# A change to a kernel

A Trainium2 kernel in raw Bass. Each change is traced through the code before it is run; then its result is given, and at the end why.

## The inputs

From the reference program:

~~~python
kernel_name = 'mk_recurrent_d2_jaxref_r8_09fd78'
~~~

The reference program's inputs, by name, type and shape:

~~~text
L0_attn_x: float32 [8, 256, 256]
L0_attn_Wq: float32 [256, 256]
L0_attn_Wk: float32 [256, 64]
L0_attn_Wv: float32 [256, 64]
L0_attn_Wo: float32 [256, 256]
L0_ffn_norm_w: float32 [256]
L0_ffn_gate_w: float32 [16, 256]
L0_ffn_gate_b: float32 [16]
L0_ffn_w1: float32 [16, 512, 256]
L0_ffn_b1: float32 [16, 512]
L0_ffn_w2: float32 [16, 256, 256]
L0_ffn_b2: float32 [16, 256]
L1_attn_wq: float32 [256, 256]
L1_attn_wk: float32 [256, 256]
L1_attn_wv: float32 [256, 256]
L1_attn_wo: float32 [256, 256]
L1_ffn_wq_gate: int32 [704, 256]
L1_ffn_s_gate: float32 [704]
L1_ffn_wq_up: int32 [704, 256]
L1_ffn_s_up: float32 [704]
L1_ffn_wq_down: int32 [256, 704]
L1_ffn_s_down: float32 [256]
~~~

## The kernel

This version passes the check below. Parts that the changes do not touch are left out, as marked.

~~~python
from contextlib import ExitStack
import numpy as np
import concourse.bass as bass
from concourse import mybir
ALU = mybir.AluOpType
ACT = mybir.ActivationFunctionType
AX = mybir.AxisListType
F32 = mybir.dt.float32
F32R = mybir.dt.float32r
BF16 = mybir.dt.bfloat16
I32 = mybir.dt.int32
U32 = mybir.dt.uint32
P = 128
B, T, D = 8, 256, 256
QT = T // P
KC = D // P
NT = B * QT
H0, G0, HD0 = 32, 8, 8
H1, HD1 = 16, 16
E, TOPK, I = 16, 4, 256
BLOCKS = NT * TOPK + E - 1
BPB = 12
HID = 704
HC = (HID + P - 1) // P
ROWS = [min(P, HID - c * P) for c in range(HC)]
EPS = 1e-5
BIG = float(2.0 ** 100)
ALPHA, LIMIT = 1.702, 7.0
NOT_A_LOGIT = -3.0e38
CHOSEN = 3.0e38
def build(nc, a, out):
    tokens = nc.dram_tensor("expert_tokens", [BLOCKS * P, 1], U32).ap()
    t_rows = nc.dram_tensor("normed_rows", [NT * P, D], F32).ap()
    y_rows = nc.dram_tensor("expert_rows", [BLOCKS * P, D], F32).ap()
    s_rows = nc.dram_tensor("attention_rows", [(NT + QT) * P, D], F32).ap()
    with ExitStack() as ctx:
        def sb(name, shape, dt=F32):
            return ctx.enter_context(nc.sbuf_tensor(name, shape, dt))
# ... lines 39 to 55 left out
        m["bank"] = [ctx.enter_context(nc.psum_tensor(f"bank{i}", [P, 512], F32)) for i in range(8)]
# ... lines 57 to 59 left out
def sems(nc, ctx, names):
    return {n: ctx.enter_context(nc.semaphore(n)) for n in names}
# ... lines 62 to 64 left out
    def then(self, ins):
        self.n += 1
        ins.then_inc(self.sem, 1)
        return ins
    def wait(self):
        self.eng.wait_ge(self.sem, self.base + self.n)
    def link(self, ins):
        self.then(ins)
        self.wait()
RSQRT_STEPS = 14
# ... lines 75 to 77 left out
    for _ in range(4):
# ... lines 79 to 81 left out
def route(nc, a, m, tokens, t_rows):
    x, mr, bank = m["x"], m["mean_rstd"], m["bank"]
    CH = 4
    with ExitStack() as ctx:
        def sb(name, shape, dt=F32):
            return ctx.enter_context(nc.sbuf_tensor(name, shape, dt))
# ... lines 88 to 120 left out
        before = sb("before", [P, P], BF16)
# ... lines 122 to 164 left out
        def _(pool):
            pool.memset(zeros[:], 0).then_inc(s["pool_set"], 1)
        @block.tensor
        def _(pe):
            pe.wait_ge(s["consts_in"], 16 * CONSTS)
            with pe.Fori(0, B) as b:
                pe.wait_ge(s["t_made"], 1 + QT * b + QT)
                for k in range(KC):
                    for i in range(QT):
                        ins = pe.transpose(bank[0][:, (k * QT + i) * P:(k * QT + i + 1) * P],
                                           t[:, i, k * P:(k + 1) * P], m["ident"][:])
                ins.then_inc(s["t_turned"], 1)
                pe.wait_ge(s["t_cols"], 1 + b + 1)
                pe.wait_ge(s["logits"], 1 + b)
                for i in range(QT):
                    for k in range(KC):
                        ins = pe.matmul(bank[1][:, i * E:(i + 1) * E], tT[:, k, i * P:(i + 1) * P],
                                        gate_w[:, k, :], start=(k == 0), stop=(k == KC - 1))
                ins.then_inc(s["logit_psum"], 1)
            pe.wait_ge(s["mask_bf"], 1)
            pe.matmul(bank[2][:, 0:NT * E], before[:], mk_bf[:].rearrange("p n e -> p (n e)"), start=True, stop=True)
            pe.matmul(bank[3][:, 0:NT * E], ones[:], mk_bf[:].rearrange("p n e -> p (n e)"),
                      start=True, stop=True).then_inc(s["counted"], 1)
        @block.scalar
        def _(act):
            with act.Fori(0, B) as b:
                act.wait_ge(s["t_turned"], 1 + b + 1)
                act.activation(tT[:].rearrange("p k t -> p (k t)"), bank[0][:], ACT.Copy).then_inc(s["t_cols"], 1)
            act.wait_ge(s["exp_in"], 1)
            act.activation(ex[:], ex[:], ACT.Exp).then_inc(s["exp_out"], 1)
# ... lines 195 to 283 left out
CONSTS = 13
def weave(attention, other, steps):
    tick, attending, beside = 0, True, True
    while attending or beside:
        if attending:
            attending = next(attention, "end") != "end"
        for _ in range(steps.get(tick, 0) if attending else 1):
            beside = beside and next(other, "end") != "end"
        tick += 1
def batches(eng, batch):
    batch(0, 0, 0, 0)
    with eng.Fori(1, B - 1) as b:
        batch(b, b * BPB - BPB, b * (BPB // 2) - BPB // 2, BPB)
    done = (B - 2) * BPB
    batch(B - 1, done, done // 2, BLOCKS - done)
def layer0(nc, a, m, tokens, t_rows, y_rows, s_rows):
    x, mr, bank = m["x"], m["mean_rstd"], m["bank"]
    S, C, MISC, HB, TB, YB = bank[0:2], bank[2:4], bank[4], bank[5], bank[6], bank[7]
    RING = bank[0:4]
    HJ = H0 // 4
    QKV = D + 2 * G0 * HD0
    ROT = D + G0 * HD0
    ROW_FILLS, KEY_FILLS = 3 * HJ, 3 * G0
    EXPERTS_AT = {1: 1, 2: 3, 3: 4, 33: 4, 66: 1, 67: 2, 68: 2, 69: 2,
                  **{t: 1 for t in range(10, 33, 2)}, **{t: 1 for t in range(35, 66, 2)}}
    with ExitStack() as ctx:
        def sb(name, shape, dt=F32):
            return ctx.enter_context(nc.sbuf_tensor(name, shape, dt))
        counts = ("xn_made xn_turned xn_cols qkv_psum rot v_made stacked q_turned q_cols k_turned k_cols "
                          "row_scores row_max max_turned max_rows shift_even shift_odd key_scores probs ctx_psum ctx_out "
                          "ctx_turned ctx_norm norm_steps s_psum s_made s_stored "
                          "picked rows_turned rows_cols hidden gate_in lin_in tanh_done lin_scaled mid acted "
                          "act_turned act_cols y_psum y_made y_stored").split()
# ... lines 317 to 326 left out
        xnT = sb("xnT", [P, KC, T])
        t1 = sb("rot_a", [P, ROT])
        t2 = sb("rot_b", [P, ROT])
        qT = sb("qT", [P, HJ, T], F32R)
        kT = sb("kT", [P, 2, 4, T], F32R)
# ... lines 332 to 369 left out
            def batch(b, first, pairs, blocks):
                def attention():
                    def send_shift(g):
                        sp.wait_ge(s["key_scores"], 1 + KEY_FILLS * b + 3 * max(g - 1, 0))
                        if g == 0:
                            sp.wait_ge(s["max_rows"], 1 + 2 * b + 2)
                        sp.dma_start(m["shift"][0:1, g % 2, :, :].bitcast(F32),
                                     nmaxT[4 * g:4 * g + 4, :].bitcast(F32)).then_inc(shift_in[g % 2], 16)
                    for _ in range(33):
                        yield
                    send_shift(0)
                    send_shift(1)
                    yield
                    for g in range(G0):
                        if 1 <= g < G0 - 1:
                            send_shift(g + 1)
                        for _ in range(4):
                            yield
                    for _ in range(4):
                        yield
                    sp.wait_ge(s["s_made"], 1 + b + 1)
                    sp.dma_start(s_rows.rearrange("(n p) d -> p n d", p=P)[:, bass.ds(b * QT, QT), :],
                                 s_sb[:]).then_inc(s["s_stored"], 16)
                    yield
                def experts():
                    yield
                    for k in range(blocks + 1 if blocks else 0):
                        if k < blocks:
                            yield
                        if k >= 1:
                            yield
                        if k < blocks:
                            yield
                        if k >= 1:
                            sp.wait_ge(s["y_made"], 1 + first + k)
                            sp.dma_start(y_rows[bass.ds((first + k - 1) * P, P), :], y[:]).then_inc(s["y_stored"], 16)
                            yield
                weave(attention(), experts(), EXPERTS_AT)
# ... lines 408 to 431 left out
            def batch(first, pairs, blocks, ahead):
                for k in range(blocks):
                    if k + 2 < blocks + ahead:
                        pool.wait_ge(s["rows_turned"], 1 + (first + k) + 1)
                        pool.wait_ge(gathered[k % 2], 16 * (pairs + k // 2 + 1))
                        gather(first + k + 2, k % 2)
# ... lines 438 to 693 left out
        def _(dve):
            V = nc.vector
# ... lines 696 to 711 left out
            STEPS = 5 * QT + 4
# ... lines 713 to 833 left out
                weave(attention(), experts(), EXPERTS_AT)
                assert c.n == STEPS, c.n
            batches(dve, batch)
def layer1(nc, a, m, y_rows, s_rows, out):
    x, mr, bank = m["x"], m["mean_rstd"], m["bank"]
    S, C, MISC, HB, TB, YB = bank[0:2], bank[2:4], bank[4], bank[5], bank[6], bank[7]
    PAIRS, GROUPS = H1 // 2, H1 // 4
    HEAD_AT = 20
    FFN_AT = {4: 1, 5: 1, 6: 1, 12: 1, 18: 1, 24: 1, 26: 1, 27: 1, 38: 1}
    ROW_FILLS, KEY_FILLS = GROUPS + PAIRS, 3 * GROUPS
    CHOICES = QT * TOPK
    with ExitStack() as ctx:
        def sb(name, shape, dt=F32):
            return ctx.enter_context(nc.sbuf_tensor(name, shape, dt))
        counts = ("s_in picked1 head_steps steps1 f_made f_tanh x_made xn_made1 xn_turned1 xn_cols1 qk_psum v_psum "
                          "v_cols stacked1 q_turned1 q_cols1 k_turned1 k_low k_high row_scores1 row_max1 max_turned1 "
                          "max_rows1 shift_even1 shift_odd1 key_scores1 probs1 ctx_psum1 ctx_out1 ctx_turned1 ctx_norm1 "
                          "cx_turned cx_cols s_psum1 s_made1 "
                          "hid_psum hid_tanh hid_mid hid_made down_psum down_made out_tanh out_mid out_made stored").split()
        s = sems(nc, ctx, ["attn_in", "ffn_in", "prep", "rows_in1"] + counts)
        shift_in = [s["shift_even1"], s["shift_odd1"]]
        w_qkv = sb("w_qkv1", [P, KC, 3 * D])
        w_o = sb("w_o1", [P, KC, D])
        raw = sb("raw", [P, KC, HID], I32)
        w_gate = sb("w_gate1", [P, KC, HID])
        w_up = sb("w_up1", [P, KC, HID])
        w_down = sb("w_down1", [P, HC, D])
        s_gate = sb("s_gate", [P, HC])
        s_up = sb("s_up", [P, HC])
        s_both = sb("s_both", [P, HC])
        s_down = sb("s_down", [P, D])
        s0 = sb("s0", [P, QT, D])
# ... lines 866 to 876 left out
        xnT = sb("xnT1", [P, KC, T])
        qs = sb("qs1", [P, QT, 4 * D])
        ks = sb("ks1", [P, QT, 4 * D])
        qT = sb("qT1", [P, PAIRS, T], F32R)
        kT = sb("kT1", [P, PAIRS, 2, T], F32R)
# ... lines 882 to 888 left out
        cx = sb("cx1", [P, QT, D])
        cxT = sb("cxT1", [P, KC, T])
        s1 = sb("s1", [P, QT, D])
        htanh = sb("htanh", [P, T])
        hmid = sb("hmid", [P, T])
        hid = sb("hid", [P, 2, T])
        down = sb("down", [P, QT, D])
# ... lines 896 to 899 left out
        def _(sp):
            for name in counts:
                sp.sem_inc(s[name], 1)
            sp.dma_start(w_qkv[:], a["wqkv1"].rearrange("(c p) n -> p c n", p=P)).then_inc(s["attn_in"], 16)
            sp.dma_start(w_o[:], a["wo1"].rearrange("(c p) n -> p c n", p=P)).then_inc(s["attn_in"], 16)
            full = HID // P
            for name, dst in (("s_gate", s_gate), ("s_up", s_up)):
                sp.dma_start(dst[:, 0:full], a[name]).then_inc(s["ffn_in"], 16)
                sp.dma_start(dst[0:ROWS[-1], full:], a[name + "_rest"]).then_inc(s["ffn_in"], 16)
            sp.dma_start(s_down[:], a["s_down"].partition_broadcast(P)).then_inc(s["ffn_in"], 16)
            sp.dma_start(raw[:], a["w_gate"].rearrange("(c p) n -> p c n", p=P)).then_inc(s["ffn_in"], 16)
            sp.wait_ge(s["prep"], 3)
            sp.dma_start(raw[:], a["w_up"].rearrange("(c p) n -> p c n", p=P)).then_inc(s["ffn_in"], 16)
            sp.wait_ge(s["prep"], 4)
            rd = raw[:].rearrange("p c n -> p (c n)")
            for c in range(HC - 1):
                sp.dma_start(rd[:, c * D:(c + 1) * D], a["w_down"][c * P:(c + 1) * P, :]).then_inc(s["ffn_in"], 16)
            sp.wait_ge(s["prep"], 5)
            sp.dma_start(rd[0:ROWS[-1], 0:D], a["w_down"][(HC - 1) * P:, :]).then_inc(s["ffn_in"], 16)
            sv = s_rows.rearrange("(n p) d -> p n d", p=P)
            ov = out.rearrange("b (i p) d -> p (b i) d", p=P)
            sp.dma_start(s0[:], sv[:, 0:QT, :]).then_inc(s["s_in"], 16)
            def next_rows(b):
                sp.wait_ge(s["x_made"], 1 + QT * b + QT)
                sp.dma_start(s0[:], sv[:, bass.ds(b * QT + QT, QT), :]).then_inc(s["s_in"], 16)
            def batch(b, last):
                def attention():
                    for t in range(27):
                        if t == HEAD_AT + 2 and not last:
                            next_rows(b + 1)
                        yield
                    for g in range(GROUPS):
                        sp.wait_ge(s["key_scores1"], 1 + KEY_FILLS * b + 3 * max(g - 1, 0))
                        if g == 0:
                            sp.wait_ge(s["max_rows1"], 1 + 2 * b + 2)
                        sp.dma_start(m["shift"][0:1, g % 2, :, :].bitcast(F32),
                                     nmaxT[4 * g:4 * g + 4, :].bitcast(F32)).then_inc(shift_in[g % 2], 16)
                        for _ in range(4):
                            yield
                    for _ in range(5):
                        yield
                    sp.wait_ge(s["out_made"], 1 + QT * b + QT)
                    sp.dma_start(ov[:, bass.ds(b * QT, QT), :], dout[:]).then_inc(s["stored"], 16)
                    yield
                for _ in attention():
                    pass
            next_rows(0)
            with sp.Fori(0, B - 1) as b:
                batch(b, False)
            batch(B - 1, True)
            sp.wait_ge(s["stored"], 1 + 16 * B)
            sp.wait_ge(s["s_in"], 1 + 16 * (B + 1))
        @block.gpsimd
        def _(pool):
            pool.memset(ready[:], 0.0).then_inc(s["picked1"], 1)
            pool.wait_ge(s["picked1"], 1 + 1)
            with pool.Fori(0, B) as b:
                pool.wait_ge(s["f_made"], 1 + QT * b)
                nc.gpsimd.tensor_copy(rows_no[:], m["slots"][:, bass.ds(b * QT, QT), :].rearrange("p i k -> p (i k)")
                                      ).then_inc(s["picked1"], 1)
                pool.wait_ge(s["picked1"], 1 + 2 * b + 2)
                nc.gpsimd.tensor_tensor(ready[:, 1:2], ready[:, 0:1], ready[:, 0:1], ALU.add).then_inc(s["picked1"], 1)
                for c in range(CHOICES):
                    nc.gpsimd.indirect_dma_start(rows[:, c, :], None, y_rows,
                                                 bass.IndirectOffsetOnAxis(rows_no[:, c:c + 1], 0)).then_inc(s["rows_in1"], 16)
                pool.wait_ge(s["rows_in1"], 16 * CHOICES * (b + 1))
        @block.tensor
        def _(pe):
            pe.wait_ge(s["attn_in"], 32)
            pe.wait_ge(s["prep"], 9)
            def batch(b, last):
                def attention():
                    yield
# ... lines 973 to 997 left out
                    for f_ in range(8):
                        src = qs if f_ < 4 else ks
                        if f_ == 0:
                            pe.wait_ge(s["stacked1"], 1 + 2 * QT * b + 2 * QT)
                        if 2 <= f_ < 6:
                            pe.wait_ge(s["q_cols1"], 1 + 4 * b + f_ - 1)
                        if f_ >= 6:
                            pe.wait_ge(s["k_low"], 1 + 4 * b + f_ - 5)
                            pe.wait_ge(s["k_high"], 1 + 4 * b + f_ - 5)
                        for c in range(2):
                            for i in range(QT):
                                j = 2 * (f_ % 4) + c
                                ins = pe.transpose(S[f_ % 2][:, (c * QT + i) * P:(c * QT + i + 1) * P],
                                                   src[:, i, j * P:(j + 1) * P], m["ident"][:])
                        ins.then_inc(s["q_turned1" if f_ < 4 else "k_turned1"], 1)
                        yield
                    pe.wait_ge(s["k_low"], 1 + 4 * b + 4)
                    pe.wait_ge(s["k_high"], 1 + 4 * b + 4)
                    for f_ in range(ROW_FILLS):
                        if f_ >= 2:
                            pe.wait_ge(s["row_max1"], 1 + ROW_FILLS * b + f_ - 1)
                        o = S[f_ % 2]
                        if f_ < GROUPS:
                            for c in range(2):
                                j = 2 * f_ + c
# ... lines 1023 to 1102 left out
                    yield
                    yield
                def feed_forward():
                    for c in range(HC + 1):
                        if c < HC:
                            r = ROWS[c]
                            if c == 0:
                                pe.wait_ge(s["xn_cols1"], 1 + b + 1)
                            pe.wait_ge(s["hid_made"], 1 + HC * b + c)
                            for n, w in enumerate((w_gate, w_up)):
                                for k in range(KC):
                                    ins = pe.matmul(HB[0:r, n * T:(n + 1) * T], w[:, k, c * P:c * P + r], xnT[:, k, :],
                                                    start=(k == 0), stop=(k == KC - 1))
                            ins.then_inc(s["hid_psum"], 1)
                        if c >= 1:
                            d_ = c - 1
                            r = ROWS[d_]
                            pe.wait_ge(s["hid_made"], 1 + HC * b + d_ + 1)
                            if d_ == 0:
                                pe.wait_ge(s["down_made"], 1 + QT * b)
                            for i, o in enumerate((TB, YB)):
                                ins = pe.matmul(o[:, 0:D], hid[0:r, d_ % 2, i * P:(i + 1) * P], w_down[0:r, d_, :],
                                                start=(d_ == 0), stop=(d_ == HC - 1))
                            ins.then_inc(s["down_psum"], 1)
                        yield
                weave(attention(), feed_forward(), FFN_AT)
# ... lines 1129 to 1131 left out
        @block.scalar
        def _(act):
            def head(b):
                for i in range(QT):
                    act.wait_ge(s["f_made"], 1 + QT * b + i + 1)
                    act.activation(ft[:, i, :], f[:, i, :], ACT.Tanh, scale=0.5).then_inc(s["f_tanh"], 1)
            def batch(b, last):
                def attention():
                    yield
                    yield
                    act.wait_ge(s["xn_turned1"], 1 + b + 1)
                    act.activation(xnT[:].rearrange("p k t -> p (k t)"), MISC[:], ACT.Copy).then_inc(s["xn_cols1"], 1)
                    yield
                    act.wait_ge(s["v_psum"], 1 + b + 1)
# ... lines 1146 to 1149 left out
                    yield
                    for f_ in range(4):
                        act.wait_ge(s["q_turned1"], 1 + 4 * b + f_ + 1)
                        act.activation(qT[:, 2 * f_:2 * f_ + 2, :].rearrange("p c t -> p (c t)"), S[f_ % 2][:],
                                       ACT.Copy).then_inc(s["q_cols1"], 1)
                        yield
                    for f_ in range(4):
                        act.wait_ge(s["k_turned1"], 1 + 4 * b + f_ + 1)
                        act.activation(kT[0:64, 2 * f_:2 * f_ + 2, 0, :], S[f_ % 2][0:64, :].rearrange("p (c t) -> p c t", c=2),
                                       ACT.Copy).then_inc(s["k_low"], 1)
                        yield
                    for t in range(14, 14 + ROW_FILLS + 1):
                        if t == HEAD_AT and not last:
                            head(b + 1)
                        yield
                    def evacuate(g):
                        act.wait_ge(s["ctx_psum1"], 1 + GROUPS * b + g + 1)
                        act.wait_ge(s["ctx_turned1"], 1 + GROUPS * b + max(g - 1, 0))
                        act.activation(ctx_sb[:, g % 2, :], C[g % 2][:, 0:T], ACT.Copy).then_inc(s["ctx_out1"], 1)
                    for g in range(GROUPS):
# ... lines 1170 to 1191 left out
                    for i in range(QT):
                        act.wait_ge(s["down_made"], 1 + QT * b + i + 1)
                        act.activation(dtanh[:, i, :], down[:, i, :], ACT.Tanh, scale=0.5).then_inc(s["out_tanh"], 1)
                    yield
                def feed_forward():
                    for c in range(HC):
                        r = ROWS[c]
                        if c == 0:
                            act.wait_ge(s["prep"], 9)
                        act.wait_ge(s["hid_psum"], 1 + HC * b + c + 1)
                        act.wait_ge(s["hid_mid"], 1 + HC * b + c)
                        act.activation(htanh[0:r, :], HB[0:r, 0:T], ACT.Tanh,
                                       scale=s_gate[0:r, c:c + 1]).then_inc(s["hid_tanh"], 1)
                        yield
                    yield
                weave(attention(), feed_forward(), FFN_AT)
            head(0)
            with act.Fori(0, B - 1) as b:
                batch(b, False)
            batch(B - 1, True)
        @block.vector
        def _(dve):
            V = nc.vector
            full = HID // P
            V.memset(kT[:].rearrange("p h g t -> p (h g t)").bitcast(F32), 0.0).then_inc(s["prep"], 1)
            V.memset(v[:], 0.0).then_inc(s["prep"], 1)
            dve.wait_ge(s["ffn_in"], 16 * 6)
            V.tensor_scalar(w_gate[:], raw[:], -128.0, None, ALU.add).then_inc(s["prep"], 1)
            dve.wait_ge(s["ffn_in"], 16 * 7)
            V.tensor_scalar(w_up[:], raw[:], -128.0, None, ALU.add).then_inc(s["prep"], 1)
            rd = raw[:].rearrange("p c n -> p (c n)")
            dve.wait_ge(s["ffn_in"], 16 * (7 + full))
            V.tensor_scalar(w_down[:, 0:full, :].rearrange("p c n -> p (c n)"), rd[:, 0:full * D], -128.0, None,
                            ALU.add).then_inc(s["prep"], 1)
            dve.wait_ge(s["ffn_in"], 16 * (8 + full))
            V.tensor_scalar(w_down[0:ROWS[-1], full, :], rd[0:ROWS[-1], 0:D], -128.0, None, ALU.add).then_inc(s["prep"], 1)
            dve.wait_ge(s["prep"], 2)
            V.memset(v[:, :, :, HD1:HD1 + 1], 1.0).then_inc(s["prep"], 1)
            V.scalar_tensor_tensor(out=s_both[:, 0:full], in0=s_gate[:, 0:full], scalar=0.5, in1=s_up[:, 0:full],
                                   op0=ALU.mult, op1=ALU.mult).then_inc(s["steps1"], 1)
            V.scalar_tensor_tensor(out=s_both[0:ROWS[-1], full:], in0=s_gate[0:ROWS[-1], full:], scalar=0.5,
                                   in1=s_up[0:ROWS[-1], full:], op0=ALU.mult, op1=ALU.mult).then_inc(s["steps1"], 1)
            dve.wait_ge(s["steps1"], 1 + 2)
            V.tensor_scalar(s_gate[:, 0:full], s_gate[:, 0:full], 0.5, None, ALU.mult).then_inc(s["prep"], 1)
            V.tensor_scalar(s_gate[0:ROWS[-1], full:], s_gate[0:ROWS[-1], full:], 0.5, None, ALU.mult).then_inc(s["prep"], 1)
            BASE = 2
            HEAD = QT * (TOPK + 2 + 2) + 3 + RSQRT_STEPS
            STEPS = 2 * QT + GROUPS
            def head(b):
# ... lines 1241 to 1278 left out
                    c.then(V.bn_aggr(mv[:, :, i], stats[:, i, :]))
                c.wait()
                c.link(V.tensor_scalar(ve[:], mv[:, 1, :], EPS, None, ALU.add))
                rsqrt(nc, c, ve[:], mv[:, 1, :], w2[:])
                dve.wait_ge(s["xn_turned1"], 1 + b)
                for i in range(QT):
                    V.tensor_scalar(xn[:, i, :], xs[i], mv[:, 0, i:i + 1], mv[:, 1, i:i + 1],
                                    ALU.subtract, ALU.mult).then_inc(s["xn_made1"], 1)
                assert c.n == HEAD, c.n
            def batch(b, last):
                c = Chain(dve, s["steps1"], 1 + b * STEPS + BASE)
                xs = [x[:, bass.ds(b * QT + i, 1), :].rearrange("p o d -> p (o d)") for i in range(QT)]
                def normalise(g):
                    dve.wait_ge(s["ctx_turned1"], 1 + GROUPS * b + g + 1)
                    o = MISC[:, 0:T].rearrange("p (i j r) -> p i j r", i=QT, j=4)
                    c.link(V.reciprocal(rec[:], o[:, :, :, HD1]))
                    V.tensor_tensor(cx[:, :, 64 * g:64 * g + 64].rearrange("p i (j d) -> p i j d", j=4), o[:, :, :, 0:HD1],
                                    rec[:].unsqueeze(3).broadcast_to([P, QT, 4, HD1]), ALU.mult).then_inc(s["ctx_norm1"], 1)
                def attention():
                    coming = iter(()) if last else head(b + 1)
                    for _ in range(4):
                        yield
                    for i in range(QT):
# ... lines 1302 to 1315 left out
                    for f_ in range(4):
                        dve.wait_ge(s["k_turned1"], 1 + 4 * b + f_ + 1)
                        V.tensor_copy(kT[64:P, 2 * f_:2 * f_ + 2, 1, :],
                                      S[f_ % 2][64:P, :].rearrange("p (c t) -> p c t", c=2)).then_inc(s["k_high"], 1)
                        yield
                    for f_ in range(ROW_FILLS):
                        dve.wait_ge(s["row_scores1"], 1 + ROW_FILLS * b + f_ + 1)
                        o = S[f_ % 2]
                        if f_ < GROUPS:
                            dst, src = nmax[:, 0, 4 * f_:4 * f_ + 4], o[:].rearrange("p (g t) -> p g t", g=4)
                        else:
                            j = f_ - GROUPS
                            dst, src = nmax[:, 1, 2 * j:2 * j + 2], o[:].rearrange("p (g t) -> p g t", g=2)
                        V.tensor_reduce(dst, src, AX.X, ALU.max, negate=True).then_inc(s["row_max1"], 1)
                        if 14 + f_ in (HEAD_AT, HEAD_AT + 1, HEAD_AT + 2):
                            next(coming, None)
                        yield
                    dve.wait_ge(s["max_turned1"], 1 + b + 1)
                    for u in range(2):
                        dve.wait_ge(shift_in[u], 1 + 16 * (GROUPS // 2) * b)
                    V.tensor_copy(nmaxT[:, 0:T], MISC[0:H1, 0:T]).then_inc(s["max_rows1"], 1)
                    V.tensor_copy(nmaxT[:, T:], MISC[0:H1, P:T]).then_inc(s["max_rows1"], 1)
                    yield
# ... lines 1339 to 1347 left out
                    yield
                    yield
                    yield
                    for i, o in enumerate((TB, YB)):
                        if i == 0:
                            dve.wait_ge(s["down_psum"], 1 + HC * b + HC)
                        V.tensor_tensor(down[:, i, :], o[:, 0:D], s_down[:], ALU.mult).then_inc(s["down_made"], 1)
                    yield
                    for i in range(QT):
                        dve.wait_ge(s["out_tanh"], 1 + QT * b + i + 1)
# ... lines 1358 to 1365 left out
                    dve.wait_ge(s["stored"], 1 + 16 * b)
                    for i in range(QT):
                        V.tensor_tensor(dout[:, i, :], xs[i], dtanh[:, i, :], ALU.add).then_inc(s["out_made"], 1)
                def feed_forward():
                    for c_ in range(HC):
                        r = ROWS[c_]
                        dve.wait_ge(s["hid_tanh"], 1 + HC * b + c_ + 1)
                        V.scalar_tensor_tensor(out=hmid[0:r, :], in0=htanh[0:r, :], scalar=1.0, in1=HB[0:r, 0:T],
                                               op0=ALU.add, op1=ALU.mult).then_inc(s["hid_mid"], 1)
                        dve.wait_ge(s["hid_mid"], 1 + HC * b + c_ + 1)
                        if c_ >= 2:
                            dve.wait_ge(s["down_psum"], 1 + HC * b + c_ - 1)
                        else:
                            dve.wait_ge(s["down_psum"], 1 + HC * b)
                        V.scalar_tensor_tensor(out=hid[0:r, c_ % 2, :], in0=HB[0:r, T:2 * T], scalar=s_both[0:r, c_:c_ + 1],
                                               in1=hmid[0:r, :], op0=ALU.mult, op1=ALU.mult).then_inc(s["hid_made"], 1)
                        yield
                    yield
                weave(attention(), feed_forward(), FFN_AT)
                assert c.n == STEPS, (c.n, STEPS)
            for _ in head(0):
                pass
            with dve.Fori(0, B - 1) as b:
                batch(b, False)
            batch(B - 1, True)
def constants():
# ... lines 1392 to 1420 left out
    full = HID // P * P
# ... lines 1422 to 1438 left out
def kernel(**inputs):
# ... lines 1440 to 1443 left out
    for name, v in {**layout(inputs), **constants()}.items():
        v = np.ascontiguousarray(v)
        arrays[f"in_{name}"] = v
        a[name] = nc.dram_tensor(f"in_{name}", v.shape, mybir.dt.from_np(v.dtype), kind="ExternalInput").ap()
    out = nc.dram_tensor("out_x", [B, T, D], F32, kind="ExternalOutput").ap()
# ... lines 1449 to 1452 left out
~~~

## The check

Each version is built for the chip and then run in the instruction-level simulator with its race detector on. The run must end, and the outputs must be finite and agree with the reference within bounds. A version can fail by a data race, a semaphore race, a deadlock, NaN or inf, wrong values, a read of memory that it has not written, or a refusal by the build. The simulator fills memory that was never written with NaN and refuses most reads of bytes that still belong to an earlier tile. The race detector takes semaphore waits and drains, with what follows from them, as order. Queue order serves between TensorE's matmuls and transposes, except in the row-tile case below; on another engine it does not order a compute instruction's write after an earlier compute instruction's read, whatever the distance. It also counts as data races, when nothing orders them, two engines on one PSUM bank and 32-partition quadrant, reads included; two matmuls from different row tiles of one tiling mode into one bank and quadrant; and two Pool instructions in which different Q7 cores both read or both write the same 16 partitions, the cores being counted from each operand's start partition. A wait on an engine's compute instruction covers its earlier compute instructions. Most reads of SBUF or PSUM bytes last written under another tensor's name are refused, padding included.

## Change 1, to the kernel above

~~~diff
--- before.py
+++ after.py
@@ -834,12 +834,19 @@
                 weave(attention(), experts(), EXPERTS_AT)
                 assert c.n == STEPS, c.n
             batches(dve, batch)
+def beside(attention, head, at):
+    for tick, _ in enumerate(attention):
+        if tick in at:
+            next(head, None)
+        yield
+    assert next(head, None) is None
 def layer1(nc, a, m, y_rows, s_rows, out):
     x, mr, bank = m["x"], m["mean_rstd"], m["bank"]
-    S, C, MISC, HB, TB, YB = bank[0:2], bank[2:4], bank[4], bank[5], bank[6], bank[7]
+    S, C, MISC, HIDDEN, DOWN = bank[0:2], bank[2:4], bank[4], bank[5:7], bank[7]
+    RING = bank[0:4]
     PAIRS, GROUPS = H1 // 2, H1 // 4
-    HEAD_AT = 20
-    FFN_AT = {4: 1, 5: 1, 6: 1, 12: 1, 18: 1, 24: 1, 26: 1, 27: 1, 38: 1}
+    HEAD_AT = {28: 0, 32: 1, 35: 2, 38: 3}
+    FFN_AT = {3: 1, 4: 1, 9: 1, 20: 1, 26: 2, 43: 1, 44: 1}
     ROW_FILLS, KEY_FILLS = GROUPS + PAIRS, 3 * GROUPS
     CHOICES = QT * TOPK
     with ExitStack() as ctx:
@@ -850,7 +857,7 @@
                           "max_rows1 shift_even1 shift_odd1 key_scores1 probs1 ctx_psum1 ctx_out1 ctx_turned1 ctx_norm1 "
                           "cx_turned cx_cols s_psum1 s_made1 "
                           "hid_psum hid_tanh hid_mid hid_made down_psum down_made out_tanh out_mid out_made stored").split()
-        s = sems(nc, ctx, ["attn_in", "ffn_in", "prep", "rows_in1"] + counts)
+        s = sems(nc, ctx, ["attn_in", "ffn_in", "cleared", "cast", "scales", "rows_in1"] + counts)
         shift_in = [s["shift_even1"], s["shift_odd1"]]
         w_qkv = sb("w_qkv1", [P, KC, 3 * D])
         w_o = sb("w_o1", [P, KC, D])
@@ -889,7 +896,7 @@
         cx = sb("cx1", [P, QT, D])
         cxT = sb("cxT1", [P, KC, T])
         s1 = sb("s1", [P, QT, D])
-        htanh = sb("htanh", [P, T])
+        htanh = sb("htanh", [P, 2, T])
         hmid = sb("hmid", [P, T])
         hid = sb("hid", [P, 2, T])
         down = sb("down", [P, QT, D])
@@ -900,6 +907,9 @@
         def _(sp):
             for name in counts:
                 sp.sem_inc(s[name], 1)
+            sv = s_rows.rearrange("(n p) d -> p n d", p=P)
+            ov = out.rearrange("b (i p) d -> p (b i) d", p=P)
+            sp.dma_start(s0[:], sv[:, 0:QT, :]).then_inc(s["s_in"], 16)
             sp.dma_start(w_qkv[:], a["wqkv1"].rearrange("(c p) n -> p c n", p=P)).then_inc(s["attn_in"], 16)
             sp.dma_start(w_o[:], a["wo1"].rearrange("(c p) n -> p c n", p=P)).then_inc(s["attn_in"], 16)
             full = HID // P
@@ -908,36 +918,40 @@
                 sp.dma_start(dst[0:ROWS[-1], full:], a[name + "_rest"]).then_inc(s["ffn_in"], 16)
             sp.dma_start(s_down[:], a["s_down"].partition_broadcast(P)).then_inc(s["ffn_in"], 16)
             sp.dma_start(raw[:], a["w_gate"].rearrange("(c p) n -> p c n", p=P)).then_inc(s["ffn_in"], 16)
-            sp.wait_ge(s["prep"], 3)
+            sp.wait_ge(s["cast"], 1)
             sp.dma_start(raw[:], a["w_up"].rearrange("(c p) n -> p c n", p=P)).then_inc(s["ffn_in"], 16)
-            sp.wait_ge(s["prep"], 4)
+            sp.wait_ge(s["cast"], 2)
             rd = raw[:].rearrange("p c n -> p (c n)")
             for c in range(HC - 1):
                 sp.dma_start(rd[:, c * D:(c + 1) * D], a["w_down"][c * P:(c + 1) * P, :]).then_inc(s["ffn_in"], 16)
-            sp.wait_ge(s["prep"], 5)
+            sp.wait_ge(s["cast"], 3)
             sp.dma_start(rd[0:ROWS[-1], 0:D], a["w_down"][(HC - 1) * P:, :]).then_inc(s["ffn_in"], 16)
-            sv = s_rows.rearrange("(n p) d -> p n d", p=P)
-            ov = out.rearrange("b (i p) d -> p (b i) d", p=P)
-            sp.dma_start(s0[:], sv[:, 0:QT, :]).then_inc(s["s_in"], 16)
             def next_rows(b):
                 sp.wait_ge(s["x_made"], 1 + QT * b + QT)
                 sp.dma_start(s0[:], sv[:, bass.ds(b * QT + QT, QT), :]).then_inc(s["s_in"], 16)
             def batch(b, last):
                 def attention():
-                    for t in range(27):
-                        if t == HEAD_AT + 2 and not last:
-                            next_rows(b + 1)
-                        yield
-                    for g in range(GROUPS):
+                    def send_shift(g):
                         sp.wait_ge(s["key_scores1"], 1 + KEY_FILLS * b + 3 * max(g - 1, 0))
                         if g == 0:
                             sp.wait_ge(s["max_rows1"], 1 + 2 * b + 2)
                         sp.dma_start(m["shift"][0:1, g % 2, :, :].bitcast(F32),
                                      nmaxT[4 * g:4 * g + 4, :].bitcast(F32)).then_inc(shift_in[g % 2], 16)
+                    for _ in range(26):
+                        yield
+                    send_shift(0)
+                    send_shift(1)
+                    yield
+                    for g in range(GROUPS):
+                        if 1 <= g < GROUPS - 1:
+                            send_shift(g + 1)
                         for _ in range(4):
                             yield
-                    for _ in range(5):
-                        yield
+                    for _ in range(4):
+                        yield
+                    if not last:
+                        next_rows(b + 1)
+                    yield
                     sp.wait_ge(s["out_made"], 1 + QT * b + QT)
                     sp.dma_start(ov[:, bass.ds(b * QT, QT), :], dout[:]).then_inc(s["stored"], 16)
                     yield
@@ -953,8 +967,7 @@
         def _(pool):
             pool.memset(ready[:], 0.0).then_inc(s["picked1"], 1)
             pool.wait_ge(s["picked1"], 1 + 1)
-            with pool.Fori(0, B) as b:
-                pool.wait_ge(s["f_made"], 1 + QT * b)
+            def gather_rows(b):
                 nc.gpsimd.tensor_copy(rows_no[:], m["slots"][:, bass.ds(b * QT, QT), :].rearrange("p i k -> p (i k)")
                                       ).then_inc(s["picked1"], 1)
                 pool.wait_ge(s["picked1"], 1 + 2 * b + 2)
@@ -963,10 +976,26 @@
                     nc.gpsimd.indirect_dma_start(rows[:, c, :], None, y_rows,
                                                  bass.IndirectOffsetOnAxis(rows_no[:, c:c + 1], 0)).then_inc(s["rows_in1"], 16)
                 pool.wait_ge(s["rows_in1"], 16 * CHOICES * (b + 1))
+            gather_rows(0)
+            full = HID // P
+            pool.wait_ge(s["ffn_in"], 16 * 6)
+            nc.gpsimd.tensor_scalar(w_gate[:], raw[:], -128.0, None, ALU.add).then_inc(s["cast"], 1)
+            pool.wait_ge(s["ffn_in"], 16 * 7)
+            nc.gpsimd.tensor_scalar(w_up[:], raw[:], -128.0, None, ALU.add).then_inc(s["cast"], 1)
+            rd = raw[:].rearrange("p c n -> p (c n)")
+            pool.wait_ge(s["ffn_in"], 16 * (7 + full))
+            nc.gpsimd.tensor_scalar(w_down[:, 0:full, :].rearrange("p c n -> p (c n)"), rd[:, 0:full * D], -128.0, None,
+                                    ALU.add).then_inc(s["cast"], 1)
+            pool.wait_ge(s["ffn_in"], 16 * (8 + full))
+            nc.gpsimd.tensor_scalar(w_down[0:ROWS[-1], full, :], rd[0:ROWS[-1], 0:D], -128.0, None,
+                                    ALU.add).then_inc(s["cast"], 1)
+            with pool.Fori(1, B) as b:
+                pool.wait_ge(s["f_made"], 1 + QT * b)
+                gather_rows(b)
         @block.tensor
         def _(pe):
             pe.wait_ge(s["attn_in"], 32)
-            pe.wait_ge(s["prep"], 9)
+            pe.wait_ge(s["cleared"], 3)
             def batch(b, last):
                 def attention():
                     yield
@@ -999,24 +1028,21 @@
                         src = qs if f_ < 4 else ks
                         if f_ == 0:
                             pe.wait_ge(s["stacked1"], 1 + 2 * QT * b + 2 * QT)
-                        if 2 <= f_ < 6:
-                            pe.wait_ge(s["q_cols1"], 1 + 4 * b + f_ - 1)
-                        if f_ >= 6:
-                            pe.wait_ge(s["k_low"], 1 + 4 * b + f_ - 5)
-                            pe.wait_ge(s["k_high"], 1 + 4 * b + f_ - 5)
+                        if f_ >= 4:
+                            pe.wait_ge(s["q_cols1"], 1 + 4 * b + f_ - 3)
                         for c in range(2):
                             for i in range(QT):
                                 j = 2 * (f_ % 4) + c
-                                ins = pe.transpose(S[f_ % 2][:, (c * QT + i) * P:(c * QT + i + 1) * P],
+                                ins = pe.transpose(RING[f_ % 4][:, (c * QT + i) * P:(c * QT + i + 1) * P],
                                                    src[:, i, j * P:(j + 1) * P], m["ident"][:])
                         ins.then_inc(s["q_turned1" if f_ < 4 else "k_turned1"], 1)
                         yield
                     pe.wait_ge(s["k_low"], 1 + 4 * b + 4)
                     pe.wait_ge(s["k_high"], 1 + 4 * b + 4)
                     for f_ in range(ROW_FILLS):
-                        if f_ >= 2:
-                            pe.wait_ge(s["row_max1"], 1 + ROW_FILLS * b + f_ - 1)
-                        o = S[f_ % 2]
+                        if f_ >= 4:
+                            pe.wait_ge(s["row_max1"], 1 + ROW_FILLS * b + f_ - 3)
+                        o = RING[f_ % 4]
                         if f_ < GROUPS:
                             for c in range(2):
                                 j = 2 * f_ + c
@@ -1103,26 +1129,28 @@
                     yield
                     yield
                 def feed_forward():
-                    for c in range(HC + 1):
+                    for c in range(HC + 2):
                         if c < HC:
                             r = ROWS[c]
                             if c == 0:
                                 pe.wait_ge(s["xn_cols1"], 1 + b + 1)
-                            pe.wait_ge(s["hid_made"], 1 + HC * b + c)
+                                pe.wait_ge(s["cast"], 4)
+                            pe.wait_ge(s["hid_made"], 1 + HC * b + max(c - 1, 0))
                             for n, w in enumerate((w_gate, w_up)):
                                 for k in range(KC):
-                                    ins = pe.matmul(HB[0:r, n * T:(n + 1) * T], w[:, k, c * P:c * P + r], xnT[:, k, :],
-                                                    start=(k == 0), stop=(k == KC - 1))
+                                    ins = pe.matmul(HIDDEN[c % 2][0:r, n * T:(n + 1) * T], w[:, k, c * P:c * P + r],
+                                                    xnT[:, k, :], start=(k == 0), stop=(k == KC - 1))
                             ins.then_inc(s["hid_psum"], 1)
-                        if c >= 1:
-                            d_ = c - 1
+                        if c >= 2:
+                            d_ = c - 2
                             r = ROWS[d_]
                             pe.wait_ge(s["hid_made"], 1 + HC * b + d_ + 1)
                             if d_ == 0:
                                 pe.wait_ge(s["down_made"], 1 + QT * b)
-                            for i, o in enumerate((TB, YB)):
-                                ins = pe.matmul(o[:, 0:D], hid[0:r, d_ % 2, i * P:(i + 1) * P], w_down[0:r, d_, :],
-                                                start=(d_ == 0), stop=(d_ == HC - 1))
+                            for i in range(QT):
+                                ins = pe.matmul(DOWN[:, i * D:(i + 1) * D], hid[0:r, d_ % 2, i * P:(i + 1) * P],
+                                                w_down[0:r, d_, :], start=(d_ == 0 and i == 0),
+                                                stop=(d_ == HC - 1 and i == QT - 1), skip_group_check=True)
                             ins.then_inc(s["down_psum"], 1)
                         yield
                 weave(attention(), feed_forward(), FFN_AT)
@@ -1132,9 +1160,11 @@
         @block.scalar
         def _(act):
             def head(b):
+                yield
                 for i in range(QT):
                     act.wait_ge(s["f_made"], 1 + QT * b + i + 1)
                     act.activation(ft[:, i, :], f[:, i, :], ACT.Tanh, scale=0.5).then_inc(s["f_tanh"], 1)
+                yield
             def batch(b, last):
                 def attention():
                     yield
@@ -1150,17 +1180,15 @@
                     yield
                     for f_ in range(4):
                         act.wait_ge(s["q_turned1"], 1 + 4 * b + f_ + 1)
-                        act.activation(qT[:, 2 * f_:2 * f_ + 2, :].rearrange("p c t -> p (c t)"), S[f_ % 2][:],
+                        act.activation(qT[:, 2 * f_:2 * f_ + 2, :].rearrange("p c t -> p (c t)"), RING[f_ % 4][:],
                                        ACT.Copy).then_inc(s["q_cols1"], 1)
                         yield
                     for f_ in range(4):
                         act.wait_ge(s["k_turned1"], 1 + 4 * b + f_ + 1)
-                        act.activation(kT[0:64, 2 * f_:2 * f_ + 2, 0, :], S[f_ % 2][0:64, :].rearrange("p (c t) -> p c t", c=2),
+                        act.activation(kT[0:64, 2 * f_:2 * f_ + 2, 0, :], RING[f_ % 4][0:64, :].rearrange("p (c t) -> p c t", c=2),
                                        ACT.Copy).then_inc(s["k_low"], 1)
                         yield
-                    for t in range(14, 14 + ROW_FILLS + 1):
-                        if t == HEAD_AT and not last:
-                            head(b + 1)
+                    for _ in range(ROW_FILLS + 1):
                         yield
                     def evacuate(g):
                         act.wait_ge(s["ctx_psum1"], 1 + GROUPS * b + g + 1)
@@ -1197,44 +1225,27 @@
                     for c in range(HC):
                         r = ROWS[c]
                         if c == 0:
-                            act.wait_ge(s["prep"], 9)
+                            act.wait_ge(s["scales"], 4)
                         act.wait_ge(s["hid_psum"], 1 + HC * b + c + 1)
-                        act.wait_ge(s["hid_mid"], 1 + HC * b + c)
-                        act.activation(htanh[0:r, :], HB[0:r, 0:T], ACT.Tanh,
+                        act.wait_ge(s["hid_mid"], 1 + HC * b + max(c - 1, 0))
+                        act.activation(htanh[0:r, c % 2, :], HIDDEN[c % 2][0:r, 0:T], ACT.Tanh,
                                        scale=s_gate[0:r, c:c + 1]).then_inc(s["hid_tanh"], 1)
                         yield
                     yield
-                weave(attention(), feed_forward(), FFN_AT)
-            head(0)
+                    yield
+                weave(attention() if last else beside(attention(), head(b + 1), HEAD_AT), feed_forward(), FFN_AT)
+            for _ in head(0):
+                pass
             with act.Fori(0, B - 1) as b:
                 batch(b, False)
             batch(B - 1, True)
         @block.vector
         def _(dve):
             V = nc.vector
-            full = HID // P
-            V.memset(kT[:].rearrange("p h g t -> p (h g t)").bitcast(F32), 0.0).then_inc(s["prep"], 1)
-            V.memset(v[:], 0.0).then_inc(s["prep"], 1)
-            dve.wait_ge(s["ffn_in"], 16 * 6)
-            V.tensor_scalar(w_gate[:], raw[:], -128.0, None, ALU.add).then_inc(s["prep"], 1)
-            dve.wait_ge(s["ffn_in"], 16 * 7)
-            V.tensor_scalar(w_up[:], raw[:], -128.0, None, ALU.add).then_inc(s["prep"], 1)
-            rd = raw[:].rearrange("p c n -> p (c n)")
-            dve.wait_ge(s["ffn_in"], 16 * (7 + full))
-            V.tensor_scalar(w_down[:, 0:full, :].rearrange("p c n -> p (c n)"), rd[:, 0:full * D], -128.0, None,
-                            ALU.add).then_inc(s["prep"], 1)
-            dve.wait_ge(s["ffn_in"], 16 * (8 + full))
-            V.tensor_scalar(w_down[0:ROWS[-1], full, :], rd[0:ROWS[-1], 0:D], -128.0, None, ALU.add).then_inc(s["prep"], 1)
-            dve.wait_ge(s["prep"], 2)
-            V.memset(v[:, :, :, HD1:HD1 + 1], 1.0).then_inc(s["prep"], 1)
-            V.scalar_tensor_tensor(out=s_both[:, 0:full], in0=s_gate[:, 0:full], scalar=0.5, in1=s_up[:, 0:full],
-                                   op0=ALU.mult, op1=ALU.mult).then_inc(s["steps1"], 1)
-            V.scalar_tensor_tensor(out=s_both[0:ROWS[-1], full:], in0=s_gate[0:ROWS[-1], full:], scalar=0.5,
-                                   in1=s_up[0:ROWS[-1], full:], op0=ALU.mult, op1=ALU.mult).then_inc(s["steps1"], 1)
-            dve.wait_ge(s["steps1"], 1 + 2)
-            V.tensor_scalar(s_gate[:, 0:full], s_gate[:, 0:full], 0.5, None, ALU.mult).then_inc(s["prep"], 1)
-            V.tensor_scalar(s_gate[0:ROWS[-1], full:], s_gate[0:ROWS[-1], full:], 0.5, None, ALU.mult).then_inc(s["prep"], 1)
-            BASE = 2
+            V.memset(kT[:].rearrange("p h g t -> p (h g t)").bitcast(F32), 0.0).then_inc(s["cleared"], 1)
+            V.memset(v[:], 0.0).then_inc(s["cleared"], 1)
+            dve.wait_ge(s["cleared"], 2)
+            V.memset(v[:, :, :, HD1:HD1 + 1], 1.0).then_inc(s["cleared"], 1)
             HEAD = QT * (TOPK + 2 + 2) + 3 + RSQRT_STEPS
             STEPS = 2 * QT + GROUPS
             def head(b):
@@ -1279,6 +1290,7 @@
                     c.then(V.bn_aggr(mv[:, :, i], stats[:, i, :]))
                 c.wait()
                 c.link(V.tensor_scalar(ve[:], mv[:, 1, :], EPS, None, ALU.add))
+                yield
                 rsqrt(nc, c, ve[:], mv[:, 1, :], w2[:])
                 dve.wait_ge(s["xn_turned1"], 1 + b)
                 for i in range(QT):
@@ -1286,7 +1298,7 @@
                                     ALU.subtract, ALU.mult).then_inc(s["xn_made1"], 1)
                 assert c.n == HEAD, c.n
             def batch(b, last):
-                c = Chain(dve, s["steps1"], 1 + b * STEPS + BASE)
+                c = Chain(dve, s["steps1"], 1 + b * STEPS)
                 xs = [x[:, bass.ds(b * QT + i, 1), :].rearrange("p o d -> p (o d)") for i in range(QT)]
                 def normalise(g):
                     dve.wait_ge(s["ctx_turned1"], 1 + GROUPS * b + g + 1)
@@ -1295,7 +1307,6 @@
                     V.tensor_tensor(cx[:, :, 64 * g:64 * g + 64].rearrange("p i (j d) -> p i j d", j=4), o[:, :, :, 0:HD1],
                                     rec[:].unsqueeze(3).broadcast_to([P, QT, 4, HD1]), ALU.mult).then_inc(s["ctx_norm1"], 1)
                 def attention():
-                    coming = iter(()) if last else head(b + 1)
                     for _ in range(4):
                         yield
                     for i in range(QT):
@@ -1316,19 +1327,17 @@
                     for f_ in range(4):
                         dve.wait_ge(s["k_turned1"], 1 + 4 * b + f_ + 1)
                         V.tensor_copy(kT[64:P, 2 * f_:2 * f_ + 2, 1, :],
-                                      S[f_ % 2][64:P, :].rearrange("p (c t) -> p c t", c=2)).then_inc(s["k_high"], 1)
+                                      RING[f_ % 4][64:P, :].rearrange("p (c t) -> p c t", c=2)).then_inc(s["k_high"], 1)
                         yield
                     for f_ in range(ROW_FILLS):
                         dve.wait_ge(s["row_scores1"], 1 + ROW_FILLS * b + f_ + 1)
-                        o = S[f_ % 2]
+                        o = RING[f_ % 4]
                         if f_ < GROUPS:
                             dst, src = nmax[:, 0, 4 * f_:4 * f_ + 4], o[:].rearrange("p (g t) -> p g t", g=4)
                         else:
                             j = f_ - GROUPS
                             dst, src = nmax[:, 1, 2 * j:2 * j + 2], o[:].rearrange("p (g t) -> p g t", g=2)
                         V.tensor_reduce(dst, src, AX.X, ALU.max, negate=True).then_inc(s["row_max1"], 1)
-                        if 14 + f_ in (HEAD_AT, HEAD_AT + 1, HEAD_AT + 2):
-                            next(coming, None)
                         yield
                     dve.wait_ge(s["max_turned1"], 1 + b + 1)
                     for u in range(2):
@@ -1348,10 +1357,10 @@
                     yield
                     yield
                     yield
-                    for i, o in enumerate((TB, YB)):
+                    for i in range(QT):
                         if i == 0:
                             dve.wait_ge(s["down_psum"], 1 + HC * b + HC)
-                        V.tensor_tensor(down[:, i, :], o[:, 0:D], s_down[:], ALU.mult).then_inc(s["down_made"], 1)
+                        V.tensor_tensor(down[:, i, :], DOWN[:, i * D:(i + 1) * D], s_down[:], ALU.mult).then_inc(s["down_made"], 1)
                     yield
                     for i in range(QT):
                         dve.wait_ge(s["out_tanh"], 1 + QT * b + i + 1)
@@ -1366,11 +1375,14 @@
                     dve.wait_ge(s["stored"], 1 + 16 * b)
                     for i in range(QT):
                         V.tensor_tensor(dout[:, i, :], xs[i], dtanh[:, i, :], ALU.add).then_inc(s["out_made"], 1)
+                    yield
                 def feed_forward():
+                    yield
                     for c_ in range(HC):
                         r = ROWS[c_]
+                        HB = HIDDEN[c_ % 2]
                         dve.wait_ge(s["hid_tanh"], 1 + HC * b + c_ + 1)
-                        V.scalar_tensor_tensor(out=hmid[0:r, :], in0=htanh[0:r, :], scalar=1.0, in1=HB[0:r, 0:T],
+                        V.scalar_tensor_tensor(out=hmid[0:r, :], in0=htanh[0:r, c_ % 2, :], scalar=1.0, in1=HB[0:r, 0:T],
                                                op0=ALU.add, op1=ALU.mult).then_inc(s["hid_mid"], 1)
                         dve.wait_ge(s["hid_mid"], 1 + HC * b + c_ + 1)
                         if c_ >= 2:
@@ -1381,10 +1393,19 @@
                                                in1=hmid[0:r, :], op0=ALU.mult, op1=ALU.mult).then_inc(s["hid_made"], 1)
                         yield
                     yield
-                weave(attention(), feed_forward(), FFN_AT)
+                weave(attention() if last else beside(attention(), head(b + 1), HEAD_AT), feed_forward(), FFN_AT)
                 assert c.n == STEPS, (c.n, STEPS)
             for _ in head(0):
                 pass
+            full = HID // P
+            dve.wait_ge(s["ffn_in"], 16 * 5)
+            V.scalar_tensor_tensor(out=s_both[:, 0:full], in0=s_gate[:, 0:full], scalar=0.5, in1=s_up[:, 0:full],
+                                   op0=ALU.mult, op1=ALU.mult).then_inc(s["scales"], 1)
+            V.scalar_tensor_tensor(out=s_both[0:ROWS[-1], full:], in0=s_gate[0:ROWS[-1], full:], scalar=0.5,
+                                   in1=s_up[0:ROWS[-1], full:], op0=ALU.mult, op1=ALU.mult).then_inc(s["scales"], 1)
+            dve.wait_ge(s["scales"], 2)
+            V.tensor_scalar(s_gate[:, 0:full], s_gate[:, 0:full], 0.5, None, ALU.mult).then_inc(s["scales"], 1)
+            V.tensor_scalar(s_gate[0:ROWS[-1], full:], s_gate[0:ROWS[-1], full:], 0.5, None, ALU.mult).then_inc(s["scales"], 1)
             with dve.Fori(0, B - 1) as b:
                 batch(b, False)
             batch(B - 1, True)
~~~

### Trace

1. Hunks in order.
- `beside` is new. Bank names become `HIDDEN = bank[5:7]`, `DOWN = bank[7]`, `RING = bank[0:4]`. `HEAD_AT` and `FFN_AT` change.
- `prep` is split into `cleared`, `cast` and `scales`, none of them in `counts`, so they start at 0. `htanh` doubles.
- SP loads `s0` first, waits on `cast`, sends shifts one group ahead and issues `next_rows` late.
- Pool peels `gather_rows(0)` and takes over the four casts.
- PE waits on `cleared`; transposes and row scores use four banks; FFN hidden uses two banks; down uses one bank with a single start.
- ACT follows the banks and waits on `scales`; its head becomes a generator.
- DVE drops the casts, computes the scales after `head(0)` behind `ffn_in`, and its FFN starts one step later.

2. Cleared and cast. The memsets raise `cleared` to 2, DVE waits for 2, and the third memset gives the 3 that PE awaits. The Pool casts raise `cast` 1 to 4. SP refills `raw` only at 1, 2 and 3, each time after the cast that read it. The casts read and write SBUF only, so Pool touches no PSUM. PE waits `cast` 4 before c=0. These close.

3. `ffn_in` counts. SP issues two DMAs for `s_gate`, two for `s_up`, one for `s_down`, then the first `raw` load. That is six, with no wait between them. Only then comes `sp.wait_ge(s["cast"], 1)`. Pool waits `16 * 6`, which is all six. Its next wait is 7, with only the seventh newly issued; then 7+5=12 after all five w_down DMAs; then 13. Each of these equals everything issued so far, so none is ambiguous.

4. The new DVE wait is `dve.wait_ge(s["ffn_in"], 16 * 5)`. Can the sixth DMA's increments meet it? The value 80 is short of the 96 that six transfers post. The `raw` load is in flight with the five small ones, and nothing makes SP hold it until DVE has waited. The Trainium skill's DMA page says that DMAs from one issuing engine do not complete in FIFO order, and that two in flight on one semaphore let a later one's engine completions fill an earlier one's count. So 80 may consist of partial counts from `s_gate` or `s_up` plus some of `raw`. Does `head(0)` before it add an order? Its inputs include `s0` and the gathered rows, and Pool's `gather_rows(0)` runs before Pool's first `ffn_in` wait. No printed line there waits for all six; part of `head` is left out, but SP's own order places no wait before `raw`. The removed code waited 6, 7, 12 and 13 before reading `s_gate` and `s_up`, so that protection went with the block. Different increments can meet the wait, and the `s_both` instructions may read scales before they land.

5. Scales otherwise. `s_both` raises `scales` to 2, DVE waits 2, `s_gate` is halved to reach 4, and ACT waits 4. The write after the read of `s_gate` is ordered. `s_down` is read behind `down_psum`, which follows PE's `cast` 4 and so all of `ffn_in`. Only step 4's wait is weak.

6. Ring banks. Fills f=0..3 use banks 0..3. f=4 waits `q_cols1` count 1, f=7 waits 4. Row fill 0 waits four `k_low` and four `k_high`. Row fill 4 waits `row_max1` 1 and row fill 11 waits 8, so each bank is released by its reader. The context lines that use banks 2 and 3 afterwards, and the lines before the transposes, are left out.

7. Down bank. d=0, i=0 starts and clears the bank's bits; i=1 without start lands on clear bits and overwrites columns 256..511; later chunks accumulate. DVE's read of both halves precedes the next batch through `down_made` at `QT * b`. The values hold.

8. Hidden banks. c=0 waits all of the previous batch. c=2 waits `hid_made` 1, after which bank 5's readers are done. c=5 waits 4, which releases chunk 3 from bank 6. `htanh[:, c % 2]` is rewritten after `hid_mid` c-1: chunk 2 needs 1, the read of chunk 0. This closes.

9. `hmid` stays single. What orders chunk c's read before chunk c+1's write on DVE? `FFN_AT` has `26: 2`. DVE's steps are: tick 3 empty, 4 chunk 0, 9 chunk 1, 20 chunk 2, 26 chunks 3 and 4 back to back. Between chunk 3's `hid` instruction, which reads `hmid`, and chunk 4's write of `hmid`, the only wait is `hid_tanh` for chunk 4. ACT's chunk 4 waits `hid_psum` 5 and `hid_mid` 3. PE's c=4 fill waits `hid_made` with max(3, 0)=3, meaning chunks 0..2. PE's d=2 part also asks only for 3. Nothing carries completion of chunk 3's read, and Vector queue order does not order that write in the check. Before the change PE's fill of c=4 waited `hid_made` 4, which ordered it. This is a data race inside the batch.

10. `next_rows(b + 1)` still waits `x_made` of batch b+1's rows. The heads sit at ticks 28, 32, 35 and 38 on ACT and DVE, while SP issues rows b+2 afterwards. The needed rows b+1 were loaded one batch earlier, so no cycle appears in the printed lines.

11. Ranking. Two faults stand: the count of 80 out of 96 in flight, reached in the prologue before any batch, and the `hmid` overwrite at tick 26. The first is met first on every schedule and is a wait that different increments can meet. The forecast is a semaphore race on `ffn_in`, with a data race as the alternative report.

Verdict before the run: it fails with a semaphore race (chance of passing: 4 in 100).

### Result

The version failed with a semaphore race.

~~~text
SemaphoreRace: DVE (I-5922) waits for semaphore $171 ffn_in >= 80, which can be met by SP (I-4786) (incremented it to 16), SP (I-4787) (incremented it to 32), SP (I-4788) (incremented it to 48), SP (I-4789) (incremented it to 64), SP (I-4790) (incremented it to 80) and also by SP (I-4786) (incremented it to 16), SP (I-4787) (incremented it to 32), SP (I-4788) (incremented it to 48), SP (I-4789) (incremented it to 64), SP (I-4790) (incremented it to 80), SP (I-4791) (incremented it to 96), SP (I-4793) (incremented it to 112): on hardware the wait may pass after either.
~~~

## Trying a fix

Step 4 names the fault: DVE I-5922 waits `ffn_in` 80, while I-4791's sixth transfer reaches 96 unordered. A count of 96 is needed; I-4793, the seventh, follows it through Pool's wait and `cast` 1. Step 9's unordered `hmid` overwrite also needs a `hid_made` wait.

~~~diff
--- before.py
+++ after.py
@@ -1382,4 +1382,5 @@
                         r = ROWS[c_]
                         HB = HIDDEN[c_ % 2]
+                        dve.wait_ge(s["hid_made"], 1 + HC * b + c_)
                         dve.wait_ge(s["hid_tanh"], 1 + HC * b + c_ + 1)
                         V.scalar_tensor_tensor(out=hmid[0:r, :], in0=htanh[0:r, c_ % 2, :], scalar=1.0, in1=HB[0:r, 0:T],
@@ -1399,5 +1400,5 @@
                 pass
             full = HID // P
-            dve.wait_ge(s["ffn_in"], 16 * 5)
+            dve.wait_ge(s["ffn_in"], 16 * 6)
             V.scalar_tensor_tensor(out=s_both[:, 0:full], in0=s_gate[:, 0:full], scalar=0.5, in1=s_up[:, 0:full],
                                    op0=ALU.mult, op1=ALU.mult).then_inc(s["scales"], 1)
~~~

At 96 the DVE wait counts all six loads, and every later increment is ordered after those six. The new `hid_made` wait names an earlier DVE instruction, so it adds no cycle and orders each `hmid` read before the next write, across batches too. No count or allocation changes. The left-out users of banks 2 and 3 remain the main risk, since the ring of four banks rests on waits there. A pass is likely. Chance of passing: 84 in 100.

The patched version passed the check.

The run confirms that the patched version has neither race in the check; it was not run on a chip. The patch cures both faults, though no run tested either hunk alone. DVE now also waits for the `w_gate` load into `raw`, which the scales do not read, so the change's freedom to compute them while that load is in flight is given up. The count of 96 was not the only remedy: a semaphore of their own for the four `s_gate` and `s_up` loads, waited in full, would have kept that freedom. The `hid_made` wait supplies the missing order at chunk 4. At chunk 0 it repeats an order that PE's own `hid_made` wait already gives.

## Why change 1 failed

The deciding rule is the message's own: different increments can meet one wait. An increment that the wait did not count is safe when it is ordered after the wait or after the increments that the wait counted. Before the change the scales were read after DVE's wait for all thirteen transfers.

A chip can be harmed too. The Trainium skill's DMA page says completion is not FIFO per issuing engine. `s_both` and `s_gate` may then use stale data.

The trace in hindsight. Step 4 decided it: 80 against the 96 of six transfers, with no SP wait before the first `raw` load. The `w_up` load is issued after all six have landed, so 96 remains the figure for stale scales.

Step 4 leans partly on left-out lines of `head`, and step 6 leaves the context lines open. The message settles the `ffn_in` wait only. The `hmid` race of step 9 was never reported by a run. By the printed lines it is real, and the patched version removes it with `dve.wait_ge(s["hid_made"], 1 + HC * b + c_)`. The patched version's result leaves no checker objection to the banks and counts of steps 6 to 8.

To carry over. When a wait moves to another engine or is lowered to a partial count, list every DMA on that semaphore that can be issued before the wait passes. A count below their total is safe only where each increment that it leaves out is ordered after the wait or after the increments that it counts, as the seventh is for a count of 96. Otherwise raise the count to take in the unordered increments, give the counted loads their own semaphore, or order the other loads behind the wait or behind the counted loads.
